# A change to a kernel

A Trainium2 kernel in raw Bass. Each change is traced through the code before it is run; then its result is given, and at the end why.

## The inputs

From the reference program:

~~~python
kernel_name = 'mk_seq_preln_d2_jaxref_r8_bd11f4'
~~~

The reference program's inputs, by name, type and shape:

~~~text
L0_attn_x: float32 [4, 256, 256]
L0_attn_Wqkv: float32 [256, 384]
L0_attn_bqkv: float32 [384]
L0_attn_Wout: float32 [256, 256]
L0_attn_bout: float32 [256]
L0_ffn_gate_w: float32 [32, 256]
L0_ffn_Wg: float32 [32, 256, 96]
L0_ffn_Wu: float32 [32, 256, 96]
L0_ffn_Wd: float32 [32, 96, 256]
L0_ffn_cWg: float32 [16, 256, 128]
L0_ffn_cWu: float32 [16, 256, 128]
L0_ffn_cWd: float32 [16, 128, 256]
L1_attn_w_in: float32 [256, 256]
L1_attn_b_in: float32 [256]
L1_attn_fm_in_w: float32 [1024, 256]
L1_attn_fm_conv_w: float32 [512, 4]
L1_attn_fm_conv_b: float32 [512]
L1_attn_fm_xproj_w: float32 [160, 512]
L1_attn_fm_dt_w: float32 [512, 128]
L1_attn_fm_dt_b: float32 [512]
L1_attn_fm_A_log: float32 [512, 16]
L1_attn_fm_D: float32 [512]
L1_attn_fm_out_w: float32 [256, 512]
L1_attn_bm_in_w: float32 [1024, 256]
L1_attn_bm_conv_w: float32 [512, 4]
L1_attn_bm_conv_b: float32 [512]
L1_attn_bm_xproj_w: float32 [160, 512]
L1_attn_bm_dt_w: float32 [512, 128]
L1_attn_bm_dt_b: float32 [512]
L1_attn_bm_A_log: float32 [512, 16]
L1_attn_bm_D: float32 [512]
L1_attn_bm_out_w: float32 [256, 512]
L1_attn_ln_g: float32 [256]
L1_attn_ln_b: float32 [256]
L1_attn_w_out: float32 [256, 256]
L1_attn_b_out: float32 [256]
L1_ffn_lut: float32 [16]
L1_ffn_gate_idx: int32 [688, 256]
L1_ffn_up_idx: int32 [688, 256]
L1_ffn_down_idx: int32 [256, 688]
~~~

## The kernel

This version passes the check below. Parts that the changes do not touch are left out, as marked.

~~~python
from contextlib import ExitStack
import numpy as np
import concourse.bass as bass
from concourse import mybir
ALU = mybir.AluOpType
ACT = mybir.ActivationFunctionType
AX = mybir.AxisListType
F32 = mybir.dt.float32
F32R = mybir.dt.float32r
U32 = mybir.dt.uint32
I32 = mybir.dt.int32
BF16 = mybir.dt.bfloat16
P = 128
D = 256
KC = D // P
NSEQ, SEQ = 4, 256
T = NSEQ * SEQ
NB = T // P
HALF = 512
NH = T // HALF
# ... lines 21 to 26 left out
NEXP, TOPK, INTER = 32, 4, 96
# ... lines 28 to 30 left out
OVER = T * TOPK // P - 1
TILES = NEXP + OVER
BOTH = 2 * (INTER + CINTER)
SHIFT = 2 * INTER
PW = SHIFT + BOTH
PAIR_W = KC * PW + 3 * D
OVER_W = KC * BOTH + 2 * D
PSLOTS, OSLOTS = 12, 16
XROW = D + 2 * NEXP
ROWS = T + P
YB = 4
LUTK = 5
BY_ACT = 2
DI, DS, DCONV, DTR = 512, 16, 4, 128
# ... lines 45 to 53 left out
LUTW = KC * (2 * FM + BW) + len(FB) * D
# ... lines 55 to 57 left out
class Core:
    def __init__(self, nc, ctx):
        self.nc, self.ctx, self.used, self.at, self.size = nc, ctx, [], {}, {}
    def sem(self, name):
        self.used.append(self.nc.alloc_semaphore(name=name))
        return self.used[-1]
    def counters(self, prefix, names, by):
        found = [self.sem(prefix + n) for n in names.split()]
# ... lines 66 to 68 left out
    def kept(self, name):
        return self.nc.alloc_semaphore(name=name)
# ... lines 71 to 77 left out
        self.at[made.name] = self.nc.sbuf_base - self.size[made.name]
        return made
    def over(self, name, shape, under, dt=F32, skip=0):
        assert skip + np.prod(shape[1:]) * 4 <= self.size[under.name] and self.size[under.name] % 32 == 0
        return self.nc.alloc_sbuf_tensor_at(name, shape, dt, offset=self.at[under.name] + skip)
# ... lines 83 to 86 left out
        return under, self.nc.alloc_sbuf_tensor_at(over, over_shape, F32R, offset=self.nc.sbuf_base - size)
# ... lines 88 to 91 left out
def constants(c, g):
    nc = c.nc
    s_set, s_const = c.sem("s_set"), c.sem("s_const")
# ... lines 95 to 105 left out
def layernorm(c, g, name, src, feat, loads=None, beside=None, xn=None, table=None):
    nc = c.nc
    sem = lambda n: c.sem(f"{name}_{n}")
    s_stat, s_aggr, s_var, s_sd, s_r, s_xn, s_tp, s_ev = map(sem, "stat aggr var sd r xn tp ev".split())
    with ExitStack() as ctx:
# ... lines 111 to 116 left out
        with nc.Block() as block:
# ... lines 118 to 122 left out
            def _(e):
# ... lines 124 to 143 left out
                for n in range(NB):
                    e.tensor_scalar(xn[:, n, :], src[:, n, :], mv[:, n, 0:1], r[:, n:n + 1],
                                    ALU.subtract, ALU.mult).then_inc(s_xn, 1)
# ... lines 147 to 163 left out
def attention(c, g, wt, beside):
    nc = c.nc
    sem = c.sem
    s_k, s_q, s_v, s_kh, s_kl, s_qh, s_ql, s_z, s_se, s_ma, s_pk, s_ea, s_ed, s_xb = map(
        sem, [f"at_{n}" for n in "k q v kh kl qh ql z se ma pk ea ed xb".split()])
    s_vz, s_bn = c.sem("at_vz"), c.sem("at_bn")
    s_vc, s_pn, s_qc = c.counters("at_", "vc pn qc", nc.gpsimd)
    s_sc, s_pt, s_pv, s_op = c.counters("at_", "sc pt pv op", nc.tensor)
# ... lines 172 to 176 left out
    with ExitStack() as ctx:
# ... lines 178 to 185 left out
        only = c.sb(ctx, "only", [P, 2])
# ... lines 187 to 231 left out
        with nc.Block() as block:
# ... lines 233 to 236 left out
            def _(e):
# ... lines 238 to 255 left out
                def copy_queries(n, u, s):
                    qb, j = divmod(u, HJ)
                    if j == 0:
# ... lines 259 to 261 left out
                        e.wait_ge(s_sc, START + n - HJ)
# ... lines 263 to 287 left out
            def _(e):
                def copied(t):
                    e.wait_ge(s_ed if t % 2 else s_ea, t // 2 + 1)
                def rows(ps, w):
# ... lines 292 to 318 left out
                rows(kvps, wt.wkv).then_inc(s_k, 1)
                for i in range(KC):
                    rows(qps[i], wt.wq[:, :, i * P:(i + 1) * P]).then_inc(s_q, 1)
# ... lines 322 to 325 left out
                def scores(n, u, s):
# ... lines 327 to 333 left out
                    mm.then_inc(s_sc, 1)
                def turn(n, u, s):
                    e.wait_ge(s_pn, START + n + 1)
                    e.wait_ge(s_pe, START + n)
                    if u % 2 == 0:
                        e.wait_ge(s_pa, START + s * (U // 2) + u // 2)
                    for kb in range(QB):
                        for gg in range(GROUPS):
                            mm = e.transpose(tps[:, kb, gg, :], prob[:, u % NP, gg, kb * P:(kb + 1) * P],
                                             g.ident[:, :])
                    mm.then_inc(s_pt, 1)
# ... lines 345 to 386 left out
            def _(e):
# ... lines 388 to 404 left out
                e.scalar_tensor_tensor(kl[:, :], kps, wt.bkv[0:KV, 0:1], kh[:, :].bitcast(F32), ALU.add,
                                       ALU.subtract).then_inc(s_kl, 1)
                for i in range(KC):
                    e.wait_ge(s_qh, i + 1)
                    e.scalar_tensor_tensor(ql[:, i, :], qps[i], wt.bq[:, i:i + 1], qh[:, i, :].bitcast(F32), ALU.add,
                                           ALU.subtract).then_inc(s_ql, 1)
# ... lines 411 to 413 left out
                def maximum(n, u, s):
                    e.wait_ge(s_sc, START + n + 1)
# ... lines 416 to 443 left out
            def _(e):
# ... lines 445 to 459 left out
                e.preload_act_table_set("exp_and_others")
# ... lines 461 to 488 left out
                def step(b, i):
# ... lines 490 to 493 left out
                    if at := unit(b, i, SCORES):
                        exps(*at)
                    if at := block_end(b, i, VALUES):
# ... lines 497 to 502 stand in the diff
    s_lt, s_lT, s_lg, s_pad, s_le, s_m8, s_mr, s_mk, s_sh, s_ex, s_me, s_sm, s_rc, s_cw, s_rk = map(
        sem, [f"rt_{n}" for n in "lt lT lg pad le m8 mr mk sh ex me sm rc cw rk".split()])
    s_1d, s_gw, s_of, s_wp, s_wo, s_k1, s_cc = map(sem, [f"rt_{n}" for n in "1d gw of wp wo k1 cc".split()])
    s_sl, s_va = sem("sl_steps"), sem("sl_va")
    s_av, s_ap, s_bv, s_ls, s_ts, s_ri, s_li, s_ox, s_oi, s_eq = map(sem, [f"sl_{n}" for n in "av ap bv ls ts ri li ox oi eq".split()])
    s_xs = sem("xs_out")
    s_wp2 = [sem(f"ex_wp{i}") for i in range(PSLOTS)]
    s_wo2 = [sem(f"ex_wo{i}") for i in range(OSLOTS)]
    XG = 6
    s_xg = [sem(f"ex_xg{i}") for i in range(XG)]
    s_sc = g.scattered
    s_z, lut_in, s_lf = sem("ex_z"), sem("ex_lut_in"), sem("ex_lf")
    s_tx, s_xc, s_gu, s_si, s_wm, s_ws, s_a, s_ta, s_ac, s_d, s_yc = map(
        sem, [f"ex_{n}" for n in "tx xc gu si wm ws a ta ac d yc".split()])
    s_eqt, s_leq, s_ad = sem("sl_eqt"), sem("lut_eq"), sem("lut_ad")
    wring = c.sb(ctx, "wring", [P, PSLOTS * PAIR_W])
    lt = c.sb(ctx, "lt", [P, 2, LCH + 3])
    eq = c.sb(ctx, "eq", [P, 4, LCH + 3], BF16)
    lut_i = c.over("lut_i", [P, LUTW], wring, I32, skip=4 * (PSLOTS - 8) * PAIR_W)
# ... lines 522 to 525 left out
    taken = (PSLOTS - 5) * PAIR_W * 4
    def temporary(name, shape, dt=F32):
        nonlocal taken
        made = c.over(name, shape, wring, dt, skip=taken)
        taken += 4 * int(np.prod(shape[1:]))
        return made
    lg, rest = (temporary(n, [P, NB, NEXP + TOPK]) for n in ("lg", "rest"))
# ... lines 533 to 535 left out
    lT = c.over("lgT", [NEXP, T], lt)
    lane, lneg, tl = (temporary(n, [P, NB, TOPK]) for n in ("lane", "lneg", "tl"))
    slot = temporary("slot", [P, NB, TOPK], I32)
    place_of = temporary("place_of", [P, NB, TOPK, P], F32R)
    tile_of = temporary("tile_of", [P, NB, TOPK, TILES + 1], F32R)
    plane = temporary("plane", [P, TOPK, TILES + 1])
    far, tsum, spare = (temporary(n, [P, TILES + 1]) for n in ("far", "tsum", "spare"))
    apart = c.over("apart", [P, TOPK, P], lt, skip=4 * T)
# ... lines 544 to 546 left out
    iot, ioe, ioo = c.sb(ctx, "iot", [P, TILES + 1]), c.sb(ctx, "ioe", [P, NEXP]), c.sb(ctx, "ioo", [P, OVER])
# ... lines 548 to 553 left out
    cmp = c.over("cmp", [P, OVER, NEXP], lt)
    li, ri = (c.sb(ctx, n, [P, TILES + 1], I32) for n in ("li", "yi"))
    iod = c.sb(ctx, "iod", [P, TOPK + TILES + 1])
# ... lines 557 to 561 left out
    a = c.over("a", [P, 2, 2, P], g.feat)
    aT = c.over("aT", [P, 2, 2, P], g.feat, skip=4 * 512)
    y = c.over("y", [P, YB, D], g.feat, skip=4 * 1024)
    xps, gups, aps, yps = (c.ps(ctx, n, [P, 2, HALF]) for n in ("xps", "gups", "aps", "yps"))
    ltps = aps[0:NEXP, :, :]
    lps = xps[:, 0, 0:NB * NEXP].rearrange("p (n e) -> p n e", n=NB)
    rps = xps[:, 1, 0:(NB + 1) * NEXP].rearrange("p (n e) -> p n e", e=NEXP)
# ... lines 569 to 574 stand in the diff
    def over_free(i):
        if i >= OSLOTS:
            return NEXP + i - OSLOTS + 1
        last = (over_at(i) + OVER_W - 1) // PAIR_W
        return 2 * (last if last >= 4 else PSLOTS + last) + 2
    def weights(t):
        if t >= NEXP:
            o = over_at(t - NEXP)
            return [wring[:, o + k * BOTH:o + (k + 1) * BOTH] for k in range(KC)], o + KC * BOTH + D, o + KC * BOTH
        o, odd = t // 2 % PSLOTS * PAIR_W, t % 2
        s = o + KC * PW
        return [wring[:, o + k * PW + odd * SHIFT:o + k * PW + odd * SHIFT + BOTH] for k in range(KC)], s + (1 + odd) * D, s
# ... lines 587 to 594 left out
        e.wait_ge(s_xg[t % XG], 16 * (t // XG + 1))
    def table_items(s):
        n, steps = LUT * LUTK, TILES - 3
        return range(min(n, n * s // steps), min(n, n * (s + 1) // steps))
# ... lines 599 to 604 stand in the diff
            def pair(p):
                o = p % PSLOTS * PAIR_W
                e.dma_start(wring[:, o:o + PAIR_W], dram["moe_two"][p, :, :]).then_inc(s_wp2[p % PSLOTS], 16)
# ... lines 608 to 615 left out
            for p in range(PSLOTS, NPAIR):
                e.wait_ge(s_d, 2 * (p - PSLOTS) + 2)
                pair(p)
            e.wait_ge(s_oi, 1)
            for i in range(OVER):
                e.wait_ge(s_d, over_free(i))
                which = e.value_load(ovi[0:1, i:i + 1], min_val=0, max_val=NEXP - 1)
# ... lines 623 to 628 stand in the diff
            e.activation(sd, var, ACT.Sqrt).then_inc(s_sd, 1)
            e.preload_act_table_set("exp_and_others")
            for b in range(NB // 2):
# ... lines 632 to 636 left out
            e.activation(lT[:, 0:HALF], ltps[:, 0, :], ACT.Copy).then_inc(s_lT, 1)
# ... lines 638 to 644 left out
            e.preload_act_table_set("silu_and_others")
            e.wait_ge(s_cw, 2)
            e.dma_start(dram["xs"][0:T, :].rearrange("(n p) d -> p n d", p=P), xnw[:, :, :]).then_inc(s_xs, 16)
            e.wait_ge(s_k1, 12)
            e.wait_ge(s_va, 1)
            for i, n in enumerate(range(NB - BY_ACT, NB)):
                if i:
                    e.wait_ge(s_ap, 2 * TOPK * i)
                for j in range(TOPK):
                    e.activation(apart[:, j, :], iop[:, :], ACT.Abs, bias=lneg[:, n, j:j + 1]).then_inc(s_ap, 1)
                e.wait_ge(s_ap, 2 * TOPK * i + TOPK)
                for j in range(TOPK):
# ... lines 657 to 675 left out
            def copy_a(t):
                e.wait_ge(s_ta, t + 1)
                if t >= 2:
                    e.wait_ge(s_d, t - 1)
                e.activation(aT[:, t % 2, :, :].rearrange("p k t -> p (k t)"), aps[:, t % 2, 0:2 * P],
                             ACT.Copy).then_inc(s_ac, 1)
            def copy_y(t):
                e.wait_ge(s_d, t + 1)
                if t >= YB:
                    e.wait_ge(s_sc[t % YB], 16 * (t // YB))
                e.activation(y[:, t % YB, :], yps[:, t % 2, 0:D], ACT.Copy).then_inc(s_yc, 1)
            copy_x(0)
            copy_x(1)
            for s in range(TILES + 2):
                if s < TILES:
                    silu(s)
                if 0 <= s - 1 < TILES:
                    copy_a(s - 1)
                if s + 2 < TILES:
# ... lines 695 to 700 stand in the diff
                e.bn_aggr(mv[:, n, :], g.stats[:, n, :]).then_inc(s_aggr, 1)
            e.wait_ge(s_aggr, NB)
            e.tensor_scalar(var, mv[:, :, 1], EPS, None, ALU.add).then_inc(s_var, 1)
# ... lines 704 to 714 left out
            for n in range(NB):
                e.tensor_scalar(xnw[:, n, 0:D], g.x[:, n, :], mv[:, n, 0:1], r[:, n:n + 1],
                                ALU.subtract, ALU.mult).then_inc(s_xn, 1)
            e.wait_ge(s_lt, 2)
            e.tensor_copy(lT[:, HALF:], ltps[:, 1, :]).then_inc(s_lT, 1)
# ... lines 720 to 726 left out
            e.tensor_tensor(xp[:, :, :], lg[:, :, 0:NEXP], m8[:, :, TOPK:TOPK + 1].broadcast_to([P, NB, NEXP]),
                            ALU.subtract).then_inc(s_sh, 1)
# ... lines 729 to 756 left out
            e.tensor_tensor(ovb[:, :], ovend[:, :], nfl[:, :], ALU.subtract).then_inc(s_sl, 1)
# ... lines 758 to 773 left out
            e.tensor_scalar(slot[:, :, :], v8[:, :, 0:TOPK], 1.0, None, ALU.subtract).then_inc(s_sl, 1)
# ... lines 775 to 779 left out
            e.scalar_tensor_tensor(tl[:, :, :], v8[:, :, 0:TOPK], 1.0, lane[:, :, :], ALU.subtract,
                                   ALU.subtract).then_inc(s_sl, 1)
            e.tensor_scalar(lneg[:, :, :], lane[:, :, :], -1.0, None, ALU.mult).then_inc(s_va, 1)
            e.wait_ge(s_sl, 21)
            for n in range(NB):
                if n < NB - BY_ACT:
                    e.tensor_tensor(place_of[:, n, :, :], iop[:, :].unsqueeze(1).broadcast_to([P, TOPK, P]),
                                    lane[:, n, :].unsqueeze(2).broadcast_to([P, TOPK, P]), ALU.is_equal).then_inc(s_av, 1)
# ... lines 788 to 799 left out
            e.scalar_tensor_tensor(li[:, :], tsum[:, :], float(T), far[:, :], ALU.add, ALU.add).then_inc(s_li, 1)
            e.tensor_tensor(plane[:, :, :], plane[:, :, :], iod[:, 0:TOPK].unsqueeze(2).broadcast_to([P, TOPK, TILES + 1]),
                            ALU.mult).then_inc(s_ts, 1)
            e.scalar_tensor_tensor(spare[:, :], tsum[:, :], 0.0, iod[:, TOPK:], ALU.is_equal, ALU.mult).then_inc(s_ts, 1)
# ... lines 804 to 810 left out
            e.wait_ge(s_wp, 1)
            e.tensor_tensor(wt.w_out[:, :, :], gw[:, :, :], wps[:, 0:1, :].broadcast_to([P, KC, D]),
                            ALU.subtract).then_inc(s_wo, 1)
# ... lines 814 to 879 left out
            for s in range(TILES):
                if s >= NEXP:
                    chosen(s)
                hidden(s)
                for m in table_items(s):
                    equal(m)
# ... lines 886 to 891 stand in the diff
            e.memset(lg[:, :, NEXP:], HIGH).then_inc(s_pad, 1)
            e.memset(mean[:, :], 1.0 / D).then_inc(s_1d, 1)
            e.memset(ones[:, :], 1.0).then_inc(s_k1, 1)
# ... lines 895 to 901 left out
            e.iota(iot[:, :], [[P, TILES + 1]], base=0, channel_multiplier=0, **small).then_inc(s_k1, 1)
            e.iota(tokm[:, :], [[P, NB]], base=-T, channel_multiplier=1, **small).then_inc(s_k1, 1)
            e.iota(iod[:, :], [[0, (TOPK + TILES + 1) // YB], [ROWS, YB]], base=0, channel_multiplier=0, **small).then_inc(s_k1, 1)
# ... lines 905 to 920 left out
            def scatter(t):
# ... lines 922 to 924 left out
                e.indirect_dma_start(dram["ys"], bass.IndirectOffsetOnAxis(ap=ri[:, t:t + 1], axis=0),
                                     y[:, t % YB, :], None).then_inc(s_sc[t % YB], 16)
            for t in range(XG):
                gather(t)
            for s in range(TILES + 3):
                if s + XG < TILES:
# ... lines 931 to 935 left out
        def _(e):
# ... lines 937 to 950 left out
            for n in range(NB):
                if n % (NB // NH) == 0:
                    e.wait_ge(s_lT, NH)
# ... lines 954 to 962 left out
            mm.then_inc(s_wp, 1)
# ... lines 964 to 973 left out
            for n in range(NB):
                if n < NB - BY_ACT:
                    e.wait_ge(s_av, n + 1)
                else:
                    e.wait_ge(s_ap, 2 * TOPK * (n - NB + BY_ACT + 1))
# ... lines 979 to 1008 left out
            def down(t):
# ... lines 1010 to 1014 left out
                e.matmul(yps[:, t % 2, 0:D], aT[:, t % 2, 1, :], wring[:, so:so + D], start=False,
                         stop=True).then_inc(s_d, 1)
# ... lines 1017 to 1042 left out
WPARTS = [slice(i * D, (i + 1) * D) for i in range(2 * DI // D)]
def in_turn(*programs):
    dues = [[next(p, NEVER), i, p] for i, p in enumerate(programs)]
# ... lines 1046 to 1067 left out
    order = []
# ... lines 1069 to 1074 left out
def mamba_weights(c, dram, dr, w):
    chunks = lambda n: dram[f"{dr}_{n}"].rearrange("(k p) n -> p k n", p=P)
    e = c.nc.sync
    w.ready = c.kept(dr + "_w_in")
# ... lines 1079 to 1085 left out
def in_weights(e, dram, dr, sc):
    e.dma_start(sc.win[:, :, :], dram[dr + "_in_wT"].rearrange("(k p) n -> p k n", p=P)).then_inc(sc.win_in, 16)
def dt_weights(e, dram, dr, sc):
    e.dma_start(sc.xp[:, :, :], dram[dr + "_xproj_wT"].rearrange("(k p) n -> p k n", p=P)).then_inc(sc.xp_in, 16)
    e.dma_start(sc.dtw[:, :], dram[dr + "_dt_wT"]).then_inc(sc.xp_in, 16)
def mamba(c, g, dram, wt, ws, acc, hh, hl, xn, sc, first_weights):
# ... lines 1092 to 1101 stand in the diff
    s_nt = sem("nt")
    s_xb, s_bcc, s_bc, s_xl, s_lr, s_dm, s_ab, s_e1, s_ln, s_mx, s_dt, s_dtc, s_u = map(
        sem, "xb bcc bc xl lr dm ab e1 ln mx dt dtc u".split())
    s_uf, s_s0 = sem("uf"), sem("s0")
    s_rb, s_rc = ([sem(f"row_{n}{i}") for i in range(w)] for n, w in (("b", BROWS), ("c", CROWS)))
    s_da, s_ub, s_sc, s_hv, s_hp, s_av, s_ap, s_sk, s_g, s_om, s_oa = map(
        sem, "da ub sc hv hp av ap sk g om oa".split())
    xi, sz, dt, u, raw, e1 = sc.xi, sc.sz, sc.dt, sc.u, sc.raw, sc.e1
    RB, RC, uB, hS, hV, hP = sc.RB, sc.RC, sc.uB, sc.hS, sc.hV, sc.hP
    with ExitStack() as ctx:
        ya = [c.ps(ctx, f"ya{i}", [P, HALF]) for i in range(2)]
        da = [c.ps(ctx, f"da{i}", [P, HALF]) for i in range(DABUF)]
        S0, S1, S2 = (c.ps(ctx, f"side{i}", [P, HALF]) for i in range(3))
# ... lines 1115 to 1120 left out
        XPARTS = DI // D
        HB = NB // NH
        mv, sm = c.sb(ctx, "ln3_mv", [P, NB, 2]), c.sb(ctx, "ln3_sm", [P, 4, NB])
        half_of = lambda seg: slice(seg % 2 * HALF, (seg % 2 + 1) * HALF)
# ... lines 1125 to 1129 left out
        def in_rows(e, k, m, to, done):
            terms = [(wp, x, q) for q in range(KC) for wp, x in ((sc.wh, hh), (sc.wh, hl), (sc.wl, hh))]
            for i, (wp, x, q) in enumerate(terms):
                if i == 3:
                    yield
                mm = e.matmul(to[:, :], wp[:, q, m * P:(m + 1) * P], x[:, q, half_of(k)], start=i == 0,
# ... lines 1136 to 1156 left out
        def project_tensor(e, k):
            e.wait_ge(s_wl, len(WPARTS) * (k // 2 + 1))
            e.wait_ge(s_hl, KC * min(k + 1, NH))
# ... lines 1160 to 1205 left out
        def rows_tensor(e, k, t0):
            e.wait_ge(sc.xp_in, 32 * (k // 2 + 1))
# ... lines 1208 to 1227 left out
        def dt_tensor(e, k, d):
# ... lines 1229 to 1231 left out
            elif d == 2:
                if k == 1:
                    e.wait_ge(s_wl, 2 * len(WPARTS))
# ... lines 1235 to 1319 left out
        def split_scalar(e, i):
            p = WPARTS[i]
            e.wait_ge(sc.win_in, 32)
            e.wait_ge(s_wl, len(WPARTS) + i)
            e.activation(S2[:, :].rearrange("p (k n) -> p k n", k=KC), sc.win[:, :, p], ACT.Copy).then_inc(s_wp, 1)
            e.activation(sc.wh[:, :, p], sc.win[:, :, p], ACT.Copy).then_inc(s_wh, 1)
# ... lines 1326 to 1344 left out
        def copy_z(e, k, m):
# ... lines 1346 to 1348 left out
            e.activation(sz[:, k % 2, m, :], GZ[k][m][:, :], ACT.Copy).then_inc(s_zc, 1)
        def skip(e, pair, b):
# ... lines 1351 to 1373 left out
        def silu_z(e, k):
            e.wait_ge(s_zc, DB * (k + 1))
            e.activation(sz[:, k % 2, :, :], sz[:, k % 2, :, :], ACT.Silu).then_inc(s_sz, 1)
# ... lines 1377 to 1389 left out
        def parts(e, k, d):
# ... lines 1391 to 1405 left out
        def silu_input(e, k):
            silu_x(e, k)
            if k == 1:
                e.wait_ge(s_zc, DB)
                e.activation(sz[:, 0, 2:DB, :], sz[:, 0, 2:DB, :], ACT.Silu).then_inc(s_s0, 1)
# ... lines 1411 to 1573 left out
        def split_vector(e, i):
            p = WPARTS[i]
            e.wait_ge(s_wp, i + 1)
            e.wait_ge(s_wh, len(WPARTS) + i + 1)
            e.tensor_tensor(sc.wl[:, :, p], S2[:, :].rearrange("p (k n) -> p k n", k=KC), sc.wh[:, :, p].bitcast(F32),
                            ALU.subtract).then_inc(s_wl, 1)
        def table_vector(e, i):
            e.wait_ge(s_lh, i + 1)
            p = LPARTS[i]
            e.tensor_tensor(sc.ll[:, p], g.lutw[:, p], sc.lh[:, p].bitcast(F32), ALU.subtract).then_inc(s_ll, 1)
# ... lines 1584 to 1619 left out
                input_vector(e, k, 0)
                yield 59
                input_vector(e, k, 1)
# ... lines 1623 to 1634 stand in the diff
                row = lambda r, at: dram["bc"][at + r % DS:at + r % DS + 1, half_of(r // (SSTEP // 2))].broadcast_to([P, HALF])
                for i in range(rows + BEHIND):
                    if i < rows:
# ... lines 1638 to 1649 left out
            def _(e):
# ... lines 1651 to 1657 left out
                for r in range((STEPS + LATE) // 2):
                    if 2 * r < STEPS:
# ... lines 1660 to 1663 left out
                        if r >= UPAIRS:
                            e.wait_ge(s_sc, 2 * (r - UPAIRS) + 2)
# ... lines 1666 to 1670 left out
                        e.tensor_tensor(uB[:, r % UPAIRS, :, :], u[:, d:d + 2, :],
                                        RB[:, r % BROWS, :].unsqueeze(1).broadcast_to([P, 2, HALF]),
                                        ALU.mult).then_inc(s_ub, 1)
                    for m in (2 * r - LATE, 2 * r - LATE + 1):
                        if m >= 0 and on_pool(m):
                            k, row = pool_steps(m), place(m)[4]
                            e.wait_ge(s_rc[row % CROWS], 16 * (row // CROWS + 1))
                            e.wait_ge(s_sc, m + 1)
# ... lines 1679 to 1683 left out
            def _(e):
# ... lines 1685 to 1688 left out
                def features(h):
                    for k in range(KC):
                        e.wait_ge(s_tp, KC * h + k + 1)
                        e.activation(g.feat[:, k, half_of(h)], TB[h][k][:, :], ACT.Copy).then_inc(s_ft, 1)
                def gelu(h, m):
                    hs = half_of(h)
                    e.wait_ge(s_in, KC * h + m + 1)
                    e.activation(acc[:, m, hs], INB[h][m][:, :], ACT.Gelu, bias=wt.b_in[:, m:m + 1]).then_inc(s_h, 1)
# ... lines 1697 to 1708 stand in the diff
                    e.wait_ge(s_x, m + 1)
                    if m >= 2:
                        e.wait_ge(s_cs, (DCONV - 1) * (m - 1))
# ... lines 1712 to 1716 left out
                    e.activation(xi[:, 0, m, :], xi[:, 0, m, :], ACT.Silu).then_inc(s_xi, 1)
                def silu_gate(m):
                    e.wait_ge(s_z, m + 1)
# ... lines 1720 to 1725 stand in the diff
                take(3)
                e.preload_act_table_set("silu_and_others")
                silu(0)
# ... lines 1729 to 1733 left out
                skip(e, 0, 0)
                skip(e, 0, 1)
                e.preload_act_table_set("natural_log_exp_and_others")
                for i, w in enumerate(ws):
# ... lines 1738 to 1743 left out
                for n in range(STEPS):
# ... lines 1745 to 1752 left out
                    if n >= DABUF:
                        if on_pool(n - DABUF):
                            e.wait_ge(s_sc, n - DABUF + 1)
# ... lines 1756 to 1769 left out
            def _(e):
                def product(n):
# ... lines 1772 to 1775 left out
                    e.wait_ge(s_sc, n + 1)
                    e.tensor_tensor(hV[:, k % CBUF, :], da[n % DABUF][:, :], RC[:, r % CROWS, :],
                                    ALU.mult).then_inc(s_hv, 1)
                def gate(pair, b):
# ... lines 1780 to 1783 left out
                    e.tensor_tensor(sz[:, seg % 2, d, :], ya[b][:, :], sz[:, seg % 2, d, :], ALU.mult).then_inc(s_g, 1)
                def sums(h):
                    at = slice(h * HB, (h + 1) * HB)
                    for j in range(TOPK):
                        e.wait_ge(s_ys[h * TOPK + j], 16)
                        if j:
                            e.wait_ge(s_yx[h], j)
                        e.tensor_tensor(g.x[:, at, :], g.x[:, at, :], sc.parts[h][:, j, :, :], ALU.add).then_inc(s_yx[h], 1)
                    e.wait_ge(s_yx[h], TOPK)
# ... lines 1793 to 1801 left out
                def normal(h):
# ... lines 1803 to 1811 left out
                    e.wait_ge(s_in1, 5 * h + 4)
                    e.tensor_tensor(r, r, q, ALU.mult).then_inc(s_in1, 1)
                    e.wait_ge(s_in1, 5 * h + 5)
# ... lines 1815 to 1828 stand in the diff
                        e.tensor_tensor(hl[:, m, half_of(h)], acc[:, m, half_of(h)], hh[:, m, half_of(h)].bitcast(F32),
                                        ALU.subtract).then_inc(s_hl, 1)
                sums(0)
                statistics(0)
# ... lines 1833 to 1843 stand in the diff
                    e.wait_ge(s_tap, m + 1)
                    to = by_seq(xi[:, 0, m, :])
                    for t in range(PADC):
# ... lines 1847 to 1853 left out
                low(1)
# ... lines 1855 to 1857 left out
                for n in range(STEPS):
# ... lines 1859 to 1870 left out
                    if on_pool(n):
# ... lines 1872 to 1874 left out
                        e.tensor_tensor_scan(hS[:, k % HBUF, way], a[:, way], uB[:, r % UPAIRS, b, way], 0.0,
                                             ALU.mult, ALU.add).then_inc(s_sc, 1)
                    else:
                        e.tensor_tensor_scan(a[:, way], a[:, way], uB[:, r % UPAIRS, b, way], 0.0,
                                             ALU.mult, ALU.add).then_inc(s_sc, 1)
# ... lines 1880 to 1893 left out
            def _(e):
# ... lines 1895 to 1897 left out
                def turn(h):
                    for k in range(KC):
                        for n in range(HB):
                            b = h * HB + n
                            e.wait_ge(s_xn, b + 1)
                            mm = e.transpose(TB[h][k][:, n * P:(n + 1) * P], xn[:, b, k * P:(k + 1) * P], g.ident[:, :])
                        mm.then_inc(s_tp, 1)
                def inputs(h, m):
# ... lines 1906 to 1909 left out
                    mm.then_inc(s_in, 1)
# ... lines 1911 to 1913 left out
                def rows(q):
# ... lines 1915 to 1917 left out
                        mm = e.matmul(to, w, xi[:, 0, q, :], start=q == 0, stop=q == DB - 1)
                        if q == DB - 1:
                            mm.then_inc(done, 1)
# ... lines 1921 to 1930 stand in the diff
                    else:
                        e.wait_ge(s_h, m + 1)
                    whole(in_rows(e, 0, m, XB[m % 2], s_x))
                e.wait_ge(s_wl, len(WPARTS))
                for m in range(2):
                    whole(in_rows(e, 0, DB + m, GZ[0][m], s_z))
                e.wait_ge(sc.xp_in, 32)
                e.wait_ge(s_tap, DB)
                for m in range(DB):
                    rows(m)
                e.wait_ge(s_h, KC * NH)
# ... lines 1942 to 1947 left out
                for pair in range(STEPS // PSTEP):
# ... lines 1949 to 1953 left out
                    for i, n in enumerate(summed(pair)):
# ... lines 1955 to 1968 left out
def finish(c, g, out, wt, acc, lh, ll):
    nc = c.nc
    sem = lambda n: c.sem("fo_" + n)
    s_t, s_z, s_bs, s_ag, s_va, s_ln, s_r, s_nw, s_x, s_xn, s_tp, s_hi, s_lo = map(
        sem, "t z bs ag va ln r nw x xn tp hi lo".split())
    s_g, s_u, s_si, s_a, s_ah, s_al, s_y, s_xo, s_o = map(sem, "g u si a ah al y xo o".split())
    M, HB = len(FB), NB // NH
    tables = [(h, m) for h in range(NH) for m in range(M)]
# ... lines 1977 to 1979 left out
    with ExitStack() as ctx:
        (gh, uh, bh, dh), (gl, ul, bl, dl) = views(lh), views(ll)
        xh, xl = (c.sb(ctx, n, [P, KC, T], F32R) for n in ("ff_xh", "ff_xl"))
# ... lines 1983 to 1995 left out
        with nc.Block() as block:
            @block.tensor
            def _(e):
                def turn(h):
                    for k in range(KC):
                        for n in range(HB):
                            e.wait_ge(s_xn, h * HB + n + 1)
                            mm = e.transpose(turned[h][:, k, n * P:(n + 1) * P], xn[:, h * HB + n, k * P:(k + 1) * P],
                                             g.ident[:, :])
                        mm.then_inc(s_tp, 1)
                def gates(i):
# ... lines 2007 to 2019 left out
                    for j, (wh, wl, sem) in enumerate(((gh, gl, s_g), (uh, ul, s_u))):
# ... lines 2021 to 2024 left out
                        mm.then_inc(sem, 1)
# ... lines 2026 to 2062 left out
            def _(e):
# ... lines 2064 to 2092 left out
                def normal(h):
                    for b in range(h * HB, (h + 1) * HB):
                        e.tensor_scalar(xn[:, b, :], g.x[:, b, :], mv[:, 1, b, 0:1], ri[:, 1, b:b + 1],
                                        ALU.subtract, ALU.mult).then_inc(s_xn, 1)
                def low_x(h):
                    for k in range(KC):
                        e.wait_ge(s_hi, h * KC + k + 1)
                        e.tensor_tensor(xl[:, k, half_of(h)], turned[h][:, k, :], xh[:, k, half_of(h)].bitcast(F32),
                                        ALU.subtract).then_inc(s_lo, 1)
# ... lines 2102 to 2113 left out
                def low(i):
                    h, m = tables[i]
                    r = FB[m][1]
                    e.wait_ge(s_ah, i + 1)
                    e.tensor_tensor(al[0:r, m, half_of(h)], a[0:r, i % 2, :], ah[0:r, m, half_of(h)].bitcast(F32),
                                    ALU.subtract).then_inc(s_al, 1)
# ... lines 2120 to 2152 left out
            def _(e):
# ... lines 2154 to 2175 left out
                e.preload_act_table_set("natural_log_exp_and_others")
# ... lines 2177 to 2183 left out
                e.preload_act_table_set("natural_log_exp_and_others")
# ... lines 2185 to 2199 left out
def build(nc, dram, out):
    with ExitStack() as ctx:
# ... lines 2202 to 2204 left out
        g.feat = c.sb(ctx, "feat", [P, KC, T])
# ... lines 2206 to 2210 left out
        dram["xs"] = nc.dram_tensor("x_rows", (ROWS, XROW), F32, kind="Internal").ap()
        dram["ys"] = nc.dram_tensor("y_rows", (TOPK * ROWS, D), F32, kind="Internal").ap()
        dram["bc"] = nc.dram_tensor("bc_rows", (2 * DS, T), F32, kind="Internal").ap()
        wt = Shared()
        chunks = lambda name: dram[name].rearrange("(k p) n -> p k n", p=P)
        wt.gate, wt.w_in, wt.w_out = (c.sb(ctx, n, [P, KC, w]) for n, w in
                                      (("gate", NEXP), ("w_in", D), ("w_out", D)))
        wt.b_in, wt.b_out = c.sb(ctx, "b_in", [P, KC]), c.sb(ctx, "b_out", [P, D])
# ... lines 2219 to 2224 stand in the diff
        wt.wq, wt.wkv = (c.sb(at, n, [P, KC, w]) for n, w in (("wq", D), ("wkv", 2 * KV)))
        wt.wout = c.sb(at, "wout", [P, HJ // 2, D])
        wt.bq, wt.bkv, wt.bout = (c.sb(at, n, [P, w]) for n, w in (("bq", KC), ("bkv", 1), ("bout", D)))
# ... lines 2228 to 2239 left out
        def later_loads():
# ... lines 2241 to 2250 left out
            e.dma_start(dram["xs"][T:ROWS, :], g.zero[:, :]).then_inc(wt.zero_in, 16)
# ... lines 2252 to 2259 left out
        acc = c.sb(ctx, "acc", [P, KC, T])
        place_of_table = c.sb(ctx, "lut_hl", [P, 2 * LUTW])
        lh, ll = (c.over(n, [P, LUTW], place_of_table, F32R, skip=4 * i * LUTW) for i, n in enumerate(("lut_h", "lut_l")))
        with ExitStack() as mm:
            wf, wb, sc = Shared(), Shared(), Shared()
            for w, dr in ((wf, "fm"), (wb, "bm")):
# ... lines 2266 to 2268 left out
                w.out = c.sb(mm, dr + "_w_o", [P, DB, D])
            at = 0
            def in_place(name, shape, dt=F32):
# ... lines 2272 to 2285 stand in the diff
            sc.uB = c.sb(mm, "uB", [P, UPAIRS, 2, HALF])
# ... lines 2287 to 2299 stand in the diff
            xn = c.over("ln3_xn", [P, NB, D], sc.u)
            mamba(c, g, dram, wt, [wf, wb], acc, hh, hl, xn, sc, first_weights)
        finish(c, g, out, wt, acc, lh, ll)
def kernel(**inputs):
# ... lines 2304 to 2307 left out
    def columns(v):
        return v.reshape(-1, P).T
# ... lines 2310 to 2320 left out
    def table_rows(idx):
        return idx.T.reshape(KC, P, -1).transpose(1, 0, 2).reshape(P, -1)
    wout = f["L0_attn_Wout"].reshape(HJ // 2, 2, GROUPS, HD, D).transpose(2, 1, 3, 0, 4)
    gate, up = f["L1_ffn_gate_idx"], f["L1_ffn_up_idx"]
# ... lines 2325 to 2327 left out
    down[:FI] = f["L1_ffn_down_idx"].T
    down = down.reshape(len(FB), P, D).transpose(1, 0, 2).reshape(P, len(FB) * D)
    arrays = {
        "x": f["L0_attn_x"].reshape(T, D), "wq": wqkv[:, :D], "wkv": wqkv[:, D:],
        "bq": columns(bqkv[:, :D]), "bkv": columns(bqkv[:, D:]),
        "wout4": wout.reshape(P, HJ // 2, D), "bout": f["L0_attn_bout"].reshape(1, D), "gate_wT": f["L0_ffn_gate_w"].T,
        "moe_two": np.concatenate(two, axis=2), "moe_own": np.concatenate(own, axis=2), "lut": f["L1_ffn_lut"].reshape(1, LUT),
        "lut_idx": np.concatenate([table_rows(gate[:FM]), table_rows(up[:FM]), table_rows(last), down], axis=1),
        "w_inT": f["L1_attn_w_in"].T, "b_in": columns(f["L1_attn_b_in"]),
        "ln_g": columns(f["L1_attn_ln_g"]), "ln_b": columns(f["L1_attn_ln_b"]),
        "w_outT": f["L1_attn_w_out"].T, "b_out": f["L1_attn_b_out"].reshape(1, D),
    }
    for dr in ("fm", "bm"):
        n = f"L1_attn_{dr}_"
        arrays |= {
            dr + "_in_wT": f[n + "in_w"].T, dr + "_xproj_wT": f[n + "xproj_w"].T, dr + "_dt_wT": f[n + "dt_w"].T,
            dr + "_conv_w": f[n + "conv_w"], dr + "_conv_b": columns(f[n + "conv_b"]),
            dr + "_dt_b": columns(f[n + "dt_b"]), dr + "_A_log": f[n + "A_log"], dr + "_D": columns(f[n + "D"]),
            dr + "_out_wT": f[n + "out_w"].T,
# ... lines 2347 to 2349 left out
    dram = {k[3:]: nc.dram_tensor(k, v.shape, mybir.dt.from_np(v.dtype), kind="ExternalInput").ap()
            for k, v in arrays.items()}
    out = nc.dram_tensor("out", (T, D), F32, kind="ExternalOutput").ap()
# ... lines 2353 to 2355 left out
~~~

## The check

Each version is built for the chip and then run in the instruction-level simulator with its race detector on. The run must end, and the outputs must be finite and agree with the reference within bounds. A version can fail by a data race, a semaphore race, a deadlock, NaN or inf, wrong values, a read of memory that it has not written, or a refusal by the build. The simulator fills memory that was never written with NaN and refuses most reads of bytes that still belong to an earlier tile.

## Change 1, to the kernel above

~~~diff
--- before.py
+++ after.py
@@ -497,6 +497,8 @@
                         heads_out(*at)
                 all_steps(e, step)
 HIGH = 3.0e38
+ROWS_SKIP, W_SKIP = 68160, 8192
+WIN_FREE = 50
 def experts(c, g, dram, wt, ctx):
     nc, sem = c.nc, c.sem
     s_aggr, s_var, s_sd, s_r, s_xn, s_tp, s_ft = map(sem, [f"ln2_{n}" for n in "aggr var sd r xn tp ft".split()])
@@ -569,6 +571,12 @@
     wps = yps[:, 0, :].rearrange("p (a d) -> p a d", a=2)
     sps = yps[:, 1, 0:TOPK * (TILES + 1)].rearrange("p (j t) -> p j t", j=TOPK)
     turned = [gups[:, 0, :], gups[:, 1, :], yps[:, 0, :], yps[:, 1, :]]
+    rows = [P, TOPK, NB // NH, D]
+    g.rows_at, g.w_at = c.at[wring.name] + ROWS_SKIP, c.at[wring.name] + W_SKIP
+    g.rows0 = c.over("rows_sum0", rows, wring, skip=ROWS_SKIP)
+    g.wh = c.over("wh_in", [P, KC, 2 * DI], wring, F32R, skip=W_SKIP)
+    g.wl = c.over("wl_in", [P, KC, 2 * DI], wring, F32R, skip=W_SKIP + 8 * KC * DI)
+    g.win = c.over("win", [P, KC, 2 * DI], wring, skip=W_SKIP + 8 * KC * DI)
     def over_at(i):
         k = i % OSLOTS
         return 4 * PAIR_W + k * OVER_W if k < 11 else (k - 11) * OVER_W
@@ -599,6 +607,12 @@
     def adds_to(m):
         l, k = divmod(m, LUTK)
         return (l - 1) * LUTK + k + 1
+    def load_rows(e, parts):
+        for i in range(TILES - YB, TILES):
+            e.wait_ge(s_sc[i % YB], 16 * (i // YB + 1))
+        for j in parts:
+            e.dma_start(g.rows0[:, j, :, :], dram["ys"][j * ROWS:j * ROWS + HALF, :]
+                        .rearrange("(n p) d -> p n d", p=P)).then_inc(g.rows_in[j], 16)
     with nc.Block() as block:
         @block.sync
         def _(e):
@@ -623,6 +637,9 @@
                 o = over_at(i)
                 e.dma_start(wring[:, o:o + OVER_W], dram["moe_own"][bass.ds(which, 1), :, :]
                             .rearrange("a p n -> (a p) n")).then_inc(s_wo2[i % OSLOTS], 16)
+            e.wait_ge(s_d, WIN_FREE)
+            e.dma_start(g.win[:, :, :], dram["fm_in_wT"].rearrange("(k p) n -> p k n", p=P)).then_inc(g.win_in, 16)
+            load_rows(e, range(TOPK // 2))
         @block.scalar
         def _(e):
             e.wait_ge(s_var, 1)
@@ -695,6 +712,7 @@
                     copy_x(s + 2)
                 if 0 <= s - 2:
                     copy_y(s - 2)
+            load_rows(e, range(TOPK // 2, TOPK))
         @block.vector
         def _(e):
             for n in range(NB):
@@ -886,6 +904,13 @@
                     if m:
                         add(m - 1)
             add(LUT * LUTK - 1)
+            e.wait_ge(g.win_in, 16)
+            e.wait_ge(s_d, TILES)
+            for p in WPARTS:
+                e.tensor_copy(g.wh[:, :, p], g.win[:, :, p]).then_inc(g.s_wh, 1)
+            for i, p in enumerate(WPARTS):
+                e.wait_ge(g.s_wh, i + 1)
+                e.tensor_tensor(g.wl[:, :, p], g.win[:, :, p], g.wh[:, :, p].bitcast(F32), ALU.subtract).then_inc(g.s_wl, 1)
         @block.gpsimd
         def _(e):
             small = dict(allow_small_or_imprecise_dtypes=True)
@@ -1092,10 +1117,11 @@
     nc = c.nc
     sem = lambda n: c.sem("mb_" + n)
     by_seq = lambda ap: ap.rearrange("p (b s) -> p b s", s=SEQ)
-    s_ys = [sem(f"ys{i}") for i in range(NH * TOPK)]
+    s_ys = g.rows_in + [sem(f"ys{i}") for i in range(TOPK)]
     s_yx = [sem(f"yx{h}") for h in range(NH)]
     s_st, s_ag, s_va, s_sd, s_in1, s_xn, s_tp, s_ft = map(sem, "st ag va sd in1 xn tp ft".split())
-    s_in, s_h, s_hh, s_hl, s_wp, s_wh, s_wl = map(sem, "in h hh hl wp wh wl".split())
+    s_in, s_h, s_hh, s_hl, s_wp = map(sem, "in h hh hl wp".split())
+    s_wh, s_wl = g.s_wh, g.s_wl
     s_pad, s_A, s_dg, s_res, s_lh, s_ll = map(sem, "pad A dg res lh ll".split())
     s_x, s_raw, s_c, s_cv, s_z, s_zc, s_xi, s_sz = map(sem, "x raw c cv z zc xi sz".split())
     s_tap, s_cs = sem("tap"), sem("cs")
@@ -1623,12 +1649,9 @@
         with nc.Block() as block:
             @block.sync
             def _(e):
-                for i in range(TILES - YB, TILES):
-                    e.wait_ge(g.scattered[i % YB], 16 * (i // YB + 1))
-                for h in range(NH):
-                    for j in range(TOPK):
-                        e.dma_start(sc.parts[h][:, j, :, :], dram["ys"][j * ROWS + h * HALF:j * ROWS + (h + 1) * HALF, :]
-                                    .rearrange("(n p) d -> p n d", p=P)).then_inc(s_ys[h * TOPK + j], 16)
+                for j in range(TOPK):
+                    e.dma_start(sc.parts[1][:, j, :, :], dram["ys"][j * ROWS + HALF:j * ROWS + T, :]
+                                .rearrange("(n p) d -> p n d", p=P)).then_inc(s_ys[TOPK + j], 16)
                 first_weights()
                 mamba_weights(c, dram, "bm", ws[1])
                 rows = STEPS // 2
@@ -1697,12 +1720,13 @@
                     e.wait_ge(s_h, KC * h + m + 1)
                     e.activation(hh[:, m, hs], acc[:, m, hs], ACT.Copy).then_inc(s_hh, 1)
                 root(0)
+                e.preload_act_table_set("gelu_and_others")
                 features(0)
+                gelu(0, 0)
+                gelu(0, 1)
+                e.preload_act_table_set("sqrt_and_others")
                 root(1)
                 e.preload_act_table_set("gelu_and_others")
-                gelu(0, 0)
-                gelu(0, 1)
-                features(1)
                 e.wait_ge(s_pad, 3)
                 e.wait_ge(ws[0].ready, ws[0].count)
                 def take(m):
@@ -1720,6 +1744,7 @@
                     e.activation(sz[:, 0, m, :], GZ[0][m][:, :], ACT.Silu).then_inc(s_zc, 1)
                 take(0)
                 take(1)
+                features(1)
                 gelu(1, 0)
                 take(2)
                 gelu(1, 1)
@@ -1815,14 +1840,6 @@
                     for n in range(h * HB, (h + 1) * HB):
                         e.tensor_scalar(xn[:, n, :], g.x[:, n, :], mv[:, n, 0:1], sm[:, 2, n:n + 1], ALU.subtract,
                                         ALU.mult).then_inc(s_xn, 1)
-                def weights(parts):
-                    for i in parts:
-                        e.tensor_copy(sc.wh[:, :, WPARTS[i]], sc.win[:, :, WPARTS[i]]).then_inc(s_wh, 1)
-                    for i in parts:
-                        p = WPARTS[i]
-                        e.wait_ge(s_wh, i + 1)
-                        e.tensor_tensor(sc.wl[:, :, p], sc.win[:, :, p], sc.wh[:, :, p].bitcast(F32),
-                                        ALU.subtract).then_inc(s_wl, 1)
                 def low(h):
                     for m in range(KC):
                         e.wait_ge(s_hh, KC * h + m + 1)
@@ -1833,11 +1850,8 @@
                 normal(0)
                 sums(1)
                 statistics(1)
+                low(0)
                 normal(1)
-                e.wait_ge(sc.win_in, 16)
-                weights(range(XPARTS))
-                low(0)
-                weights(range(XPARTS, len(WPARTS)))
                 e.wait_ge(ws[0].ready, ws[0].count)
                 for m in range(DB):
                     e.wait_ge(s_raw, m + 1)
@@ -1921,10 +1935,11 @@
                 turn(0)
                 inputs(0, 0)
                 inputs(0, 1)
-                turn(1)
                 e.wait_ge(s_wl, XPARTS)
                 e.wait_ge(s_hl, KC)
                 for m in range(DB):
+                    if m == 2:
+                        turn(1)
                     if m >= 2:
                         inputs(1, m - 2)
                         e.wait_ge(s_tap, m - 1)
@@ -2219,6 +2234,8 @@
         wt.ln = c.sb(ctx, "ln_gb", [P, 2, KC])
         s_x = [c.kept(f"x_in{q}") for q in range(NB // 2)]
         g.scattered = [c.kept(f"rows_out{i}") for i in range(YB)]
+        g.rows_in = [c.kept(f"rows_in{j}") for j in range(TOPK)]
+        g.win_in, g.s_wh, g.s_wl = c.kept("win_in"), c.kept("mb_wh"), c.kept("mb_wl")
         g.stats = c.sb(ctx, "x_stats", [P, NB, 6])
         wt.at_in, wt.late_in, wt.zero_in = c.kept("at_in"), c.kept("late_in"), c.kept("zero_in")
         at = ctx.enter_context(ExitStack())
@@ -2272,14 +2289,13 @@
                 nonlocal at
                 at += 4 * int(np.prod(shape[1:]))
                 return c.over(name, shape, place_of_table, dt, skip=at - 4 * int(np.prod(shape[1:])))
-            sc.wh = in_place("wh_in", [P, KC, 2 * DI], F32R)
-            sc.wl = c.over("wl_in", [P, KC, 2 * DI], place_of_table, F32R, skip=at)
-            sc.win = in_place("win", [P, KC, 2 * DI])
+            assert g.w_at == c.at[place_of_table.name]
+            sc.wh, sc.wl, sc.win, at = g.wh, g.wl, g.win, 16 * KC * DI
             sc.xp, sc.dtw = in_place("wxp", [P, DB, DTR + 2 * DS]), in_place("wdt", [P, DI])
             sc.dg = in_place("conv_diag", [P, DB, PADC, P])
             sc.raw = in_place("raw", [P, 2, NHS, SEQ + 2 * PADC])
             sc.lh, sc.ll = lh, ll
-            sc.win_in, sc.xp_in = c.kept("win_in"), c.kept("xp_in")
+            sc.win_in, sc.xp_in = g.win_in, c.kept("xp_in")
             sc.xi, sc.sz = (c.sb(mm, n, [P, 2, DB, HALF]) for n in ("xi", "sz"))
             sc.dt, sc.u = (c.sb(mm, n, [P, DB, HALF]) for n in ("dt", "u"))
             sc.RB, sc.RC = c.sb(mm, "rows_B", [P, BROWS, HALF]), c.sb(mm, "rows_C", [P, CROWS, HALF])
@@ -2287,13 +2303,13 @@
             sc.hV, sc.hP, sc.hS = (c.sb(mm, n, [P, w, HALF]) for n, w in (("hV", CBUF), ("hP", PBUF), ("hS", HBUF)))
             parts = [P, TOPK, NB // NH, D]
             assert c.at[sc.hS.name] == c.at[sc.hV.name] + c.size[sc.hV.name] + c.size[sc.hP.name]
-            sc.parts = [c.over("rows_sum0", parts, sc.sz),
+            assert g.rows_at == c.at[sc.sz.name]
+            sc.parts = [g.rows0,
                         nc.alloc_sbuf_tensor_at("rows_sum1", parts, F32, offset=c.at[sc.hV.name])]
             sc.zero = c.sb(mm, "zero", [P, NHS])
             sc.dtr, sc.e1 = c.over("dtr", [P, HALF], g.feat), c.over("e1", [P, 2, HALF], g.feat, skip=8 * HALF)
             sc.bcr = c.over("bcr", [2 * DS, HALF], g.feat, skip=12 * HALF)
             def first_weights():
-                in_weights(nc.sync, dram, "fm", sc)
                 mamba_weights(c, dram, "fm", wf)
                 dt_weights(nc.sync, dram, "fm", sc)
             hh, hl = (c.sb(mm, n, [P, KC, T], F32R) for n in ("hh", "hl"))
~~~

### Trace

1. Hunks in order.
   - Constants ROWS_SKIP=68160, W_SKIP=8192, WIN_FREE=50.
   - `experts`: new views `g.rows0`, `g.wh`, `g.wl`, `g.win` laid over `wring`; `g.wl` and `g.win` have the same offset.
   - `load_rows`: waits on the scatters, then DMAs from `dram["ys"]` into `g.rows0`, `g.rows_in[j]` +16.
   - Sync: after the overflow weight loads, wait `s_d` ≥ 50, DMA into `g.win`, then rows j=0,1.
   - Scalar: rows j=2,3 at its end.
   - Vector: split of the weights into `g.wh`, `g.wl` at its end.
   - `mamba`: semaphores `s_ys`, `s_wh`, `s_wl` come partly from `g`.
   - Mamba sync: only half 1 of the rows is loaded.
   - Mamba scalar: gelu(0,·) before root(1), features(1) after take(1).
   - Mamba vector: weights block gone, low(0) before normal(1).
   - Mamba tensor: turn(1) moves to m==2.
   - `build`: kept semaphores, address assertions, `in_weights` for fm dropped.

2. Sizes of the new views. KC=2, DI=512, so `[P, KC, 2*DI]` is 2048 words = 8192 bytes. `g.wh` is bytes 8192..16384 of `wring`. `g.win` and `g.wl` start at 8192 + 8*2*512 = 16384 and end at 24576. `g.rows0` is 4*4*256 words = 16384 bytes, 68160..84544.

   CINTER is left out, so BOTH = B stays symbolic: PAIR_W = 2*(192+B)+768 = 1152+2B, OVER_W = 2B+512, `wring` = 48*(1152+2B) bytes. `over` asserts 84544 ≤ that size, which needs B ≥ 305. Below 305 the build would refuse; the layout `k < 11` against 8 pair slots and 5 in the other 4 points to a B above 384, so the assertion holds.

3. Who else uses bytes 16384..24576 of `wring`, and until when? `over_at(i)`: `k = i % OSLOTS`, and for k ≥ 11 the start is `(k - 11) * OVER_W`. OVER = 1024*4/128 - 1 = 31, so i runs 0..30.
   - First trip i=0: k=0, at 4*PAIR_W, out of the way.
   - Middle i=15: k=15, tile 47, read until `s_d` = 48.
   - Second round i=27..30: k=11..14, tiles 59..62.
   - Last i=30: k=14, start 3*OVER_W words, end 4*OVER_W words.

   In bytes, k=14 is 12*(2B+512)..16*(2B+512). For B=448 that is 16896..22528; for B=512 it is 18432..24576; at the bound B=305 it is 13464..17952. Every admissible B overlaps `g.win` at 16384..24576. For B=448, k=13 (11264..16896, i=29, tile 61) overlaps as well.

4. What orders the `g.win` DMA against these? The loads wait `e.wait_ge(s_d, over_free(i))`, with `over_free(30)` = 32+30-16+1 = 47. So sync issues the weights of tile 62 once 47 tiles are down, `.then_inc(s_wo2[14], 16)`. Next on the same queue comes `e.wait_ge(s_d, WIN_FREE)`, that is 50, then the DMA into `g.win`.

   `s_d` rises once per tile, in `down(t)`: `.then_inc(s_d, 1)`. Value 50 means tiles 0..49 have finished. Tile 62 has read nothing from its slot yet; its matmuls read `wring[:, so:so+D]` and the gate/up columns of `weights(62)` up to `s_d` = 63.

   Does anything else hold the win DMA back? Sync waits neither on `s_wo2[14]` nor on a later `s_d`. The TensorE waits on `s_wo2` for its own load, which says nothing about `g.win`. So the win DMA writes bytes that tile 62's matmuls read, without order. It also writes over the bytes of load i=30, an earlier DMA of the same queue whose completion nobody on sync awaited; the Trainium skill's DMA page states that two DMAs through one engine or queue are not ordered in their writes and that only the completion semaphore orders them.

5. Could the count 50 be right by another reading, such as a renumbered tile order? `weights(t)` for t ≥ NEXP uses `over_at(t - NEXP)` directly, `chosen(s)` is called for s ≥ 32 in rising order, and `for s in range(TILES)` runs to 62. With `s_d` = 50, tiles 50..62 remain, i = 18..30, among which k = 13 and 14 lie on the region. The unordered pair stands on every schedule: no wait in the printed lines links the DMA to tiles 61 or 62.

6. Is `g.wh` (8192..16384) also early? Vector waits `e.wait_ge(g.win_in, 16)` and `e.wait_ge(s_d, TILES)`, 63, before its first `tensor_copy`. That wait covers all tensor reads of the ring, closing the question for `wh`. `g.wl` overwrites `g.win` in place, same element positions, after `e.wait_ge(g.s_wh, i + 1)`: each part's copy has finished reading, and the subtraction reads and writes the same addresses.

7. `g.rows0` at 68160..84544 lies on slots of the k < 11 group. `load_rows` waits for i = 59..62: `s_sc[3]` ≥ 240 (15 tiles 3..59), `s_sc[0..2]` ≥ 256 (16 tiles each). A scatter of tile t reads `y` after `s_yc`, itself after `s_d` ≥ t+1, so all 63 downs are finished before the first row DMA. All rows of `ys` have landed too. This one is ordered.

8. Semaphores in mamba. `s_wl` reaches 4 in `experts`; tensor's `e.wait_ge(s_wl, XPARTS)` = 2 and `e.wait_ge(s_wl, len(WPARTS))` = 4 are met, and `split_scalar` waits 4+i and `win_in` ≥ 32 for the second direction's load, whose issue stands in lines left out. `s_ys` has indices 0..3 from `g.rows_in` and 4..7 new; `sums(h)` waits on `h * TOPK + j` at 16. Consistent.

9. Deadlock in the new mamba order?
   - Vector: sums(1), statistics(1), low(0), normal(1). low(0) needs `s_hh`, from scalar after gelu(0,·), which needs tensor inputs(0,·) and features(0); none of these needs normal(1).
   - Scalar's root(1) follows statistics(1), issued before low(0).
   - Tensor's turn(1) at m=2 needs `s_xn` from normal(1), which needs root(1).
   - take(0), take(1) need m=0,1 only, and features(1) follows.

   No cycle is printed. The banks behind `TB[1]` are in lines left out.

10. Weighing. The `g.win` DMA released at `s_d` ≥ 50 collides with the weights of tile 62 (and for most widths tile 61): a write against matmul reads and against an earlier DMA's write, nothing ordering either pair. Wrong values would follow from the overwritten weights, but the race detector should report the unordered pair first. The forecast is a data race.

Verdict before the run: it fails with a data race (chance of passing: 4 in 100).

### Result

The version failed with a data race.

~~~text
RaceCondition: Single-core race (core 0)
WRITE(win_1417) without proper synchronization with prior op WRITE(wring) that updates ex_wo13 to 32, but this WRITE only waited on ex_wo13 >= 16. Both are SDMA packets (numbered per (queue, engine) ring, over the whole run, in the order their producers registered them): prior is packets on HWDGE queue of SP (qSPDynamicHW) engines 0,1,2,3,4,5,6,7,8,9,10,11,12,13,14,15 (#65 on engine 0); current is packets on HWDGE queue of SP (qSPDynamicHW) engines 0,1,2,3,4,5,6,7,8,9,10,11,12,13,14,15 (#67 on engine 0): same ring (engine 0), but no packet from #65 up to (not including) #67 carries DMB or WB,  [cut]
Prior Instruction I-1895 :  SP DMACopy out=[dt.float32@wring_set+2816:[[24576, 128], [1, 1408]], R64[SP_bcreg0_lo:SP_bcreg0_hi]] in=[dt.float32@in_moe_own_set:R[SP_tmp_1893][[1408, 128], [1, 1408]], R64[SP_bcreg0_lo:SP_bcreg0_hi]] queue=qSPDynamicHW mode=Copy oob_is_err=True cce_op=AluOpType.bypass single_packet=False ant_dge_precooked=True  update:S[ex_wo13]+=16
Current Instruction I-1912 :  SP DMACopy wait:S[ex_d]>=50 out=[dt.float32@win_1417_set:[[2048, 128], [1024, 2], [1, 1024]]] in=[dt.float32@in_fm_in_wT_set:[[1024, 128], [131072, 2], [1, 1024]]] queue=qSPDynamicHW mode=Copy oob_is_err=True cce_op=AluOpType.bypass single_packet=False ant_dge_precooked=True  update:S[win_in]+=16
  Fi
~~~

## Trying a fix

Steps 4 and 5 found it. `wring_set+2816`, length 1408, is k=13 (i=29, tile 61), bytes 11264 to 16896; `win_1417` starts at 16384. `ex_d` at 50 implies only `ex_wo13` at 16. Tile 62 also lies there, so `WIN_FREE` must be `TILES`.

~~~diff
--- before.py
+++ after.py
@@ -499,5 +499,5 @@
 HIGH = 3.0e38
 ROWS_SKIP, W_SKIP = 68160, 8192
-WIN_FREE = 50
+WIN_FREE = TILES
 def experts(c, g, dram, wt, ctx):
     nc, sem = c.nc, c.sem
~~~

At 63, `s_d` proves that the matmuls of tiles 61 and 62 have waited for their weight loads and finished reading, so both the writes and the reads precede the `g.win` DMA. All 63 increments come without this DMA, so it adds no deadlock, and no address moves. The split and the early row loads stay in `experts`. The remaining risk is a fault hidden behind the first, likely in mamba's new order over PSUM banks that left-out lines assign. Chance of passing: 88 in 100.

The patched version passed the check.

The pass confirms that a release at 63 orders the `g.win` DMA after every ring load and read that it overlaps; the patched version was not run on a chip. It cures the fault. It gives up the overlap of that load with tiles 50 to 62. Raw weights placed over k = 0 and 1, last read by tiles 48 and 49, would be covered by the count 50 as far as the ring goes. Whether the buffers of `mamba` leave those bytes free rests on left-out lines. No hunk was tested alone, and the mamba risk was a guess at left-out lines.

## Why change 1 failed

The deciding rule, in the Trainium skill's DMA page, is that two DMAs on one queue are not ordered in their writes and that the completion semaphore orders them. Before the change, `in_weights` for fm was issued in mamba, behind the waits on `g.scattered`, so every tile was finished. A chip would be harmed: tiles 61 and 62 may multiply by overwritten weights, or `g.win` may keep expert bytes (not run).

The trace in hindsight. The forecast of a data race was right. Step 4 decided it, with the overlap counted in step 3, whose "k=13 (11264..16896, i=29, tile 61)" is the slot that the message reports, while steps 4 and 10 put tile 62 first. The printed row settles step 2's open width: `PAIR_W` is 2048, B is 448 and the ring is 98304 bytes, so the bound 84544 holds. The TensorE wait on `s_wo2` in step 4 and the `s_yc` wait before a scatter in step 7 rest on left-out lines. The pass of the patched version, which keeps the rows, semaphores and mamba order, bears out steps 7 to 9 for the simulator only.

To carry over. When a buffer is laid over a ring that is still being refilled, list every slot its bytes touch and the last tile of each, then check that the released count covers the largest of them; being on the same DMA queue as the earlier load does not order the writes.
